# A change to a kernel

A Trainium2 kernel in raw Bass. Each change is traced through the code before it is run; then its result is given, and at the end why.

## The inputs

From the reference program:

~~~python
kernel_name = 'mk_gnn_preln_d4_gnn_r16_56ef97'
~~~

The reference program's inputs, by name, type and shape:

~~~text
x: float32 [3125, 128]
src: int32 [100000]
dst: int32 [100000]
edge_weight: float32 [100000]
L0_gnn_W_msg: float32 [2, 256, 256]
L0_gnn_b_msg: float32 [2, 256]
L0_gnn_W_ih: float32 [2, 384, 256]
L0_gnn_W_hh: float32 [2, 384, 128]
L0_gnn_b_ih: float32 [2, 384]
L0_gnn_b_hh: float32 [2, 384]
L1_gnn_W: float32 [128, 128]
L1_gnn_b: float32 [128]
L2_gnn_W_src: float32 [128, 128]
L2_gnn_b_src: float32 [128]
L2_gnn_W_dst: float32 [128, 128]
L2_gnn_b_dst: float32 [128]
L2_gnn_W_v: float32 [128, 128]
L2_gnn_b_v: float32 [128]
L3_gnn_W1: float32 [128, 128]
L3_gnn_b1: float32 [128]
L3_gnn_W_self: float32 [128, 128]
L3_gnn_W_neigh: float32 [128, 128]
L3_gnn_b_sage: float32 [128]
L3_gnn_W2: float32 [128, 128]
L3_gnn_b2: float32 [128]
~~~

## The kernel

This version passes the check below. Parts that the changes do not touch are left out, as marked.

~~~python
import concourse.bass as bass
from concourse import mybir
from contextlib import ExitStack
N = 3125
E = 100000
P = 128
F = 128
NBR = -(-N // P)
NB = 28
NG = NB // 4
TAIL = N - (NBR - 1) * P
TILE = 128
CT = 4
CE = CT * TILE
NC = 196
R = 4
IT = NC // R
EB = 7
TR = EB * P
FULL = E // TILE
REST = E - FULL * TILE
BIG = 1e30
EPS = 1e-5
NONE = 4096
WIN = 256
NT = -(-E // TILE)
NW = NT // 2
NCH = 7
CW = 512
MC = NCH * CW
X0 = N
PADC = MC - 1
ORDER = [6, 0, 1, 2, 3, 4, 5]
AEV = [2, 1, 3, 4, 5, 6, 7]
GRP = [(b, min(4, NBR - b)) for b in range(0, NBR, 4)]
NQ = NCH * len(GRP)
NTL = NCH * NBR
PAYR = 8
ADJ = NBR * P * MC
def build(nc, a, out):
    f32, bf16, i32 = mybir.dt.float32, mybir.dt.bfloat16, mybir.dt.int32
    ALU, ACT, AX = mybir.AluOpType, mybir.ActivationFunctionType, mybir.AxisListType
    ctx = ExitStack()
    with ctx:
        def sb(name, shape, dt=f32):
            return ctx.enter_context(nc.sbuf_tensor(name, shape, dt))
        def sem(name):
            return ctx.enter_context(nc.semaphore(name))
        def dram(name, shape, dt=f32):
            return nc.dram_tensor(name, shape, dt).ap()
# ... lines 51 to 56 left out
        tab_sv = dram("tab_sv", (NBR * P, 2 * F))
# ... lines 58 to 62 left out
        X = sb("X", [P, NBR, F])
        AH = sb("AH", [P, NBR, 2 * F])
        A = AH[:, :, 0:F]
        H = AH[:, :, F:2 * F]
        V = sb("V", [P, NB, F])
        HTx = sb("HTx", [P, NB * P + 1])
        HT = HTx[:, 0:NB * P]
        AT = V[:, :, :].rearrange("p b c -> p (b c)")
        VT = sb("VT", [P, NB * P])
        NWB = 29
        WT = sb("WT", [P, NWB, P])
        WD = sb("WD", [P, 5, P])
        brow = sb("brow", [1, 512])
        bmcol = sb("bmcol", [P, 2, 2])
        US = sb("US", [P, 2, 2, 3 * P])
# ... lines 78 to 80 left out
        ident = sb("ident", [P, P])
# ... lines 82 to 84 left out
        src_e = sb("src_e", [P, TR])
# ... lines 86 to 96 left out
        nident = sb("nident", [P, P])
# ... lines 98 to 124 left out
        hd = sb("hd", [P, 4])
        hdj = sb("hdj", [P, NCH, 4])
        pay = sb("pay", [P, PAYR, 2, 2])
        place = sb("place", [P, PAYR, 2], i32)
        dup = sb("dup", [P, 2, 2])
        tri = sb("tri", [P, P])
        stage = sb("stage", [P, R, CT], i32)
        G = sb("G", [P, R, CT, 2 * F])
        mring = sb("mring", [P, R, CE], bf16)
        ST = sb("ST", [P, 2, CE])
        OSF = sb("OSF", [P, 2, CT, 2 * F])
        OS = OSF[:, :, :, 0:F]
        RB = sb("RB", [P, 2, CE + 1])
        D01 = sb("D01", [P, 2, 2 * CE])
        GZ = VT[:, 0:R * CE].rearrange("p (s k f) -> p s k f", s=R, f=F)
        HM = VT[:, R * CE:(R + 2) * CE].rearrange("p (s e) -> p s e", s=2)
        DN = HT[:, 0:2 * CE].rearrange("p (s e) -> p s e", s=2)
        sring = HT[:, 2 * CE:4 * CE].bitcast(bf16).rearrange("p (s e) -> p s e", s=R)
        M2 = sb("M2", [P, 2, 2, 512])
        Ee, NV = M2[:, 0, :, :], M2[:, 1, :, :]
# ... lines 145 to 149 left out
        WN = big[:, 0:NWB * P].rearrange("p (b c) -> p b c", c=P)
        EV = big[:, 0:2 * 4 * 256].rearrange("p (s k c) -> p s k c", s=2, c=256)
        TF = M2[:, :, :, :].rearrange("p a b c -> p (a b c)")[:, 0:EB * F].rearrange("p (b f) -> p b f", f=F)
        P_t = V[:, 0:EB, :]
        lead = V[:, EB:2 * EB, :]
        fbc = V[:, 2 * EB:3 * EB, :]
        S_t = V[:, 3 * EB:4 * EB, :]
        rows_i = big[:, 0:NB * TILE].rearrange("p (j e) -> p j e", e=TILE).bitcast(i32)
        junk, head_t = (OSF[:, :, :, :].rearrange("p a b c -> p (a b c)")[:, k * TR:(k + 1) * TR].rearrange("p (b e) -> p b e", e=TILE) for k in range(2))
        src_f, first_t = (D01[:, :, :].rearrange("p a b -> p (a b)")[:, k * TR:(k + 1) * TR].rearrange("p (b e) -> p b e", e=TILE) for k in range(2))
        halves = AH[:, :, :].bitcast(bf16)
        split1, split2 = halves[:, :, 0:F], halves[:, :, F:2 * F]
        off_f = big[:, 0:NT]
        spare = big[:, 784:784 + NT]
        wsp = big[:, 1568:1568 + 2 * NT].bitcast(bf16).rearrange("p (t c) -> p t c", c=4)
        eqs = big[:, 3136:3136 + 512].bitcast(bf16).rearrange("p (s k e) -> p s k e", s=2, k=2)
        eqt = big[:, 3648:3648 + 256].bitcast(bf16).rearrange("p (s k e) -> p s k e", s=2, k=2)
        adj = big[:, 0:4 * 2 * CW].rearrange("p (s c u) -> p s c u", s=4, u=2)
        resid = big[:, 0:NBR * F].rearrange("p (b f) -> p b f", f=F)
        m2 = M2[:, :, :, :].rearrange("p a b c -> p (a b c)")
        dst_t, prev_t, sel = m2[:, 0:784], m2[:, 784:784 + 785], m2[:, 1600:1600 + P]
        onehot = m2[:, 0:4 * CW].rearrange("p (k c) -> p k c", c=CW)
        d01 = D01[:, :, :].rearrange("p a b -> p (a b)")
        col_t, tmp_t = d01[:, 0:784], d01[:, 784:1568]
        xcol_i = ST[:, :, :].rearrange("p a b -> p (a b)")[:, 0:784].bitcast(i32)
        rb = RB[:, :, :].rearrange("p a b -> p (a b)")
        xcols, xrows = rb[:, 0:CW], rb[:, CW:2 * CW].rearrange("p (k f) -> p k f", f=F)
        osf = OSF[:, :, :, :].rearrange("p a b c -> p (a b c)").bitcast(bf16)
        ring = [osf[:, 0:2048], osf[:, 2048:4096], ST[:, :, :].rearrange("p a b -> p (a b)").bitcast(bf16),
                mring[:, :, :].rearrange("p a b -> p (a b)")]
        PS = ctx.enter_context(nc.psum_tensor("PS", [P, 8, 512], f32))
        cleared = sem("cleared")
# ... lines 182 to 208 left out
        mev = sem("mev")
        gr = sem("gr")
        gact = sem("gact")
        gdve = sem("gdve")
        osem = sem("osem")
        zsem = sem("zsem")
        turn = sem("turn")
        staged = sem("staged")
        gath = [sem(f"gath{h}") for h in range(R)]
        scaled = sem("scaled")
        xt = sem("xt")
        scan = sem("scan")
        back = sem("back")
        ev = sem("ev")
        odma = [sem(f"odma{q}") for q in range(2)]
        mld = [sem(f"mld{h}") for h in range(R)]
        ga = sem("ga")
        gv = sem("gv")
        ge = sem("ge")
        gx = sem("gx")
        gfront = sem("gfront")
        gback = sem("gback")
        hm = sem("hm")
        dif = sem("dif")
# ... lines 233 to 239 left out
        gstaged = sem("gstaged")
        ggath = [sem(f"ggath{h}") for h in range(R)]
        zeroed = sem("zeroed")
# ... lines 243 to 269 left out
        SUM = [0, 1, 2, 4]
        BQ, B2 = 0, 384
        adj_v = adj_d[0:ADJ, :].rearrange("(r c) u -> r c u", c=MC)
        def KB(g):
            return min(4, NBR - 4 * g)
        def fori(eng, p, body):
            if p == 0:
                body(0, True)
                with eng.Fori(1, IT) as i:
                    body(i, False)
            else:
                with eng.Fori(0, IT) as i:
                    body(i, False)
        @block.sync
        def _(sp):
# ... lines 285 to 307 left out
            for tile, name in ((dst_i, "dst"), (src_i, "src"), (w_t, "edge_weight")):
                nfull = FULL // P
                sp.dma_start(tile[:, 0:nfull, :], a[name][0:nfull * P * TILE].rearrange("(b p e) -> p b e", p=P, e=TILE)).then_inc(ld, 16)
                sp.dma_start(tile[0:FULL - nfull * P, nfull, :], a[name][nfull * P * TILE:FULL * TILE].rearrange("(p e) -> p e", e=TILE)).then_inc(ld, 16)
                sp.dma_start(tile[FULL - nfull * P:FULL - nfull * P + 1, nfull, 0:REST], a[name][FULL * TILE:E].rearrange("(o e) -> o e", o=1)).then_inc(ld, 16)
# ... lines 313 to 326 left out
            def adj_load(d, n):
                j, b = ORDER[n // NBR], n % NBR
                sp.dma_start(adj[:, n % 4, :, :], adj_v[b * P:(b + 1) * P, j * CW:(j + 1) * CW, :]).then_inc(tld[n % 4], 16)
            def cnt_load(q):
                j, (b0, nb) = ORDER[q // len(GRP)], GRP[q % len(GRP)]
                sp.dma_start(ring[q % 4][:, 0:nb * CW].rearrange("p (b c) -> p b c", c=CW), cnt_d[j, :, b0:b0 + nb, :]).then_inc(cld[q % 4], 16)
            def cnt_store(q):
                j, (b0, nb) = ORDER[q // len(GRP)], GRP[q % len(GRP)]
                sp.wait_ge(cvt, (q // len(GRP)) * NBR + b0 + nb)
                sp.dma_start(cnt_d[j, :, b0:b0 + nb, :], ring[q % 4][:, 0:nb * CW].rearrange("p (b c) -> p b c", c=CW)).then_inc(cnst[q % 4], 16)
# ... lines 337 to 350 left out
            def weight_pass():
                for n in range(NTL):
                    if n >= 4:
                        sp.wait_ge(tdone, n - 3)
                    adj_load(2, n)
            def count_pass(k):
                for c in range(4):
                    sp.wait_ge(cnst[c], 16 * len(range(c, NQ, 4)))
                for q in range(NQ):
                    sp.wait_ge(gdone, (k + 1) * NQ + max(0, q - 3))
                    cnt_load(q)
            def att_pass():
                sp.wait_ge(segst, 16)
                def load(h, c):
                    at = bass.ds(c * CE, CE)
                    sp.dma_start(GZ[:, h, :, :], run_d[at, :].rearrange("(k e) f -> e k f", e=TILE)).then_inc(gld[h], 16)
                    sp.dma_start(mring[:, h, :], cut_d[at].partition_broadcast(P)).then_inc(gld[h], 16)
                    sp.dma_start(sring[:, h, :], seg_d[at].partition_broadcast(P)).then_inc(gld[h], 16)
                def store(q, c):
                    sp.wait_ge(ev, c + 1)
                    sp.dma_start(frac_d[bass.ds(c * CE, CE), :].rearrange("(k e) f -> e k f", e=TILE), OSF[:, q, :, :]).then_inc(odma[q], 16)
                for h in range(R):
                    load(h, h)
                def body(i, first, last):
                    for h in range(R):
                        c = i * R + h
                        if not last:
                            sp.wait_ge(dif, c + 1)
                            load(h, c + R)
                        if not (first and h < 2):
                            store(h % 2, c - 2)
                body(0, True, False)
                with sp.Fori(1, IT - 1) as i:
                    body(i, False, False)
                body(IT - 1, False, True)
                for c in (NC - 2, NC - 1):
                    store(c % 2, c)
# ... lines 388 to 390 left out
            for g in range(NG):
                sp.wait_ge(mev, MEV_L2 + g + 1)
                sp.dma_start(tab_sv[g * 512:g * 512 + KB(g) * P, :].rearrange("(k p) f -> p k f", p=P), EV[:, g % 2, 0:KB(g), :]).then_inc(attst[g % 2], 16)
            sp.dma_start(tab_d[0:NBR * P, :].rearrange("(j p) f -> p j f", p=P), V[:, 0:NBR, :]).then_inc(tabst, 16)
            sp.wait_ge(zsc, 16 * NBR)
# ... lines 396 to 398 left out
            for b in range(nf):
                sp.dma_start(at_tiles[b * P:(b + 1) * P, :], TF[:, b, :]).then_inc(zt, 16)
            sp.dma_start(at_tiles[nf * P:NC * CT, :], TF[0:NC * CT - nf * P, nf, :]).then_inc(zt, 16)
            sp.wait_ge(zt, 16 * (nf + 1))
            att_pass()
# ... lines 404 to 410 left out
        def _(pool):
            pool.memset(ident[:, :], 0.0).then_inc(cst, 1)
            pool.memset(ones[:, :], 1.0).then_inc(cst, 1)
            pool.memset(nident[:, :], 0.0).then_inc(cst2, 1)
            pool.wait_ge(cst2, 1)
            pool.affine_select(out=nident[:, :], in_=nident[:, :], compare_op=ALU.not_equal, fill=-1.0, base=0,
# ... lines 417 to 425 left out
            pool.affine_select(out=tri[:, :], in_=tri[:, :], compare_op=ALU.is_gt, fill=0.0, base=0,
                               pattern=[[1, P]], channel_multiplier=-1).then_inc(cst2, 1)
            pool.iota(iota_c[:, :].bitcast(i32), pattern=[[1, CW]], base=0, channel_multiplier=0).then_inc(cst2, 1)
            pool.wait_ge(cst, 1)
            pool.affine_select(out=ident[:, :], in_=ident[:, :], compare_op=ALU.not_equal, fill=1.0, base=0,
                               pattern=[[-1, P]], channel_multiplier=1).then_inc(cst, 1)
            def rows_of(dest, table, idx, done):
                pool.indirect_dma_start(dest, None, table, bass.IndirectOffsetOnAxis(ap=idx, axis=0)).then_inc(done, 16)
            pool.wait_ge(dpad, 32)
            pool.wait_ge(cg, 1)
# ... lines 436 to 438 left out
            pool.wait_ge(setup, 102)
            pool.iota(spare.bitcast(i32), pattern=[[TILE, NT]], base=ADJ, channel_multiplier=1).then_inc(spr, 1)
            pool.wait_ge(maskst, 48)
            for j in range(NB):
                rows_of(wlast[:, j:j + 1], wsum_d, last_i[:, j:j + 1], wg)
            def scatter():
                pool.wait_ge(filled, 16 * NBR)
                for w in range(NW):
                    s = w % PAYR
                    pool.wait_ge(payd, w + 1)
                    for k in range(2):
                        t = 2 * w + k
                        pool.indirect_dma_start(adj_d, bass.IndirectOffsetOnAxis(ap=place[:, s, k:k + 1], axis=0), pay[:, s, k, :], None).then_inc(sct[s], 16)
            def att_pass():
                pool.wait_ge(mev, MEV_L2 + NG)
                for j in range(NBR):
                    pool.indirect_dma_start(run_d, bass.IndirectOffsetOnAxis(ap=head_i[:, j:j + 1], axis=0), V[:, j, :], None).then_inc(zsc, 16)
                pool.wait_ge(tabst, 16)
                for b in range(EB):
                    rows_of(TF[:, b, :], tab_d, tfirst_i[:, b:b + 1], tfg)
                for q in range(2):
                    pool.wait_ge(attst[q], 16 * ((NG + 1 - q) // 2))
                def body(i, first):
                    for h in range(R):
                        pool.wait_ge(gstaged, i * R + h + 1)
                        pool.sem_inc(turn, 1)
                        for k in range(CT):
                            rows_of(G[:, h, k, :], tab_sv, stage[:, h, k:k + 1], ggath[h])
                fori(pool, 1, body)
            scatter()
            pool.wait_ge(runz, 64)
            att_pass()
            for q in range(2):
                pool.wait_ge(odma[q], 16 * (NC // 2))
            for j in range(NBR):
                rows_of(AH[:, j, :], frac_d, last_i[:, j:j + 1], agg[j // 4])
        @block.tensor
        def _(pe):
            def turn4(bank, blocks):
                for k, b in enumerate(blocks):
                    last = nc.tensor.transpose(PS[:, bank, k * P:(k + 1) * P], b, ident[:, :])
                return last
            state = {"tr": 0}
            def turn_nodes(src):
                for g in range(NG):
                    turn_group(src, g)
            def turn_group(src, g):
                n = state["tr"]
                if n >= 2:
                    pe.wait_ge(tre, n - 1)
                turn4(4 + n % 2, [src(4 * g + k) for k in range(KB(g))]).then_inc(tr, 1)
                state["tr"] += 1
# ... lines 491 to 551 left out
            def merge_pass():
                def keys(w):
                    if w >= 2:
                        pe.wait_ge(eqd, w - 1)
                    for k in range(2):
                        t = 2 * w + k
                        last = nc.tensor.matmul(PS[:, w % 2, k * P:(k + 1) * P], off_f[:, t:t + 1].to_broadcast([P, P]), ident[:, :], start=True, stop=True)
                    last.then_inc(keyed, 1)
                def sums(w):
                    s = w % 2
                    pe.wait_ge(eqd, w + 1)
                    if w >= 2:
                        pe.wait_ge(payd, w - 1)
                    for k in range(2):
                        for m in range(2):
                            nc.tensor.matmul(PS[:, 2 + s, k * 4:(k + 1) * 4], eqs[:, s, m, k * P:(k + 1) * P], wsp[:, 2 * w + m, :], start=m == 0, stop=m == 1)
                    nc.tensor.matmul(PS[:, 2 + s, 8:9], eqt[:, s, 0, :], wsp[:, 2 * w, 3:4], start=True, stop=True)
                    nc.tensor.matmul(PS[:, 2 + s, 9:10], eqs[:, s, 0, P:2 * P], wsp[:, 2 * w, 3:4], start=True, stop=False)
                    nc.tensor.matmul(PS[:, 2 + s, 9:10], eqt[:, s, 1, :], wsp[:, 2 * w, 3:4], start=False, stop=True).then_inc(ddm, 1)
                pe.wait_ge(prep2, 2)
                keys(0)
                for w in range(NW):
                    if w + 1 < NW:
                        keys(w + 1)
                    sums(w)
            def dense_pass(d, tile, after):
                f = {"n": 0}
                def fold(bank, w):
                    f["n"] += 1
                    pe.wait_ge(xrd, d + 1)
                    pe.wait_ge(ohd, NCH * d + f["n"])
                    for k in range(4):
                        last = nc.tensor.matmul(PS[:, bank, 0:w], xrows[:, k, :], onehot[:, k, 0:w], start=False, stop=k == 3, skip_group_check=True)
                    last.then_inc(acc, 1)
# ... lines 586 to 601 left out
            def counts(d, take):
                def tile(ci, b, o):
                    q = ci * len(GRP) + b // 4
                    if d == 0:
                        pe.wait_ge(cvt, ci * NBR + b + 1)
                    elif b % 4 == 0:
                        pe.wait_ge(cld[q % 4], 16 * (take * len(range(q % 4, NQ, 4)) + q // 4 + 1))
                    rhs = ring[q % 4][:, (b % 4) * CW:(b % 4 + 1) * CW]
                    for k, h in enumerate((split1, split2, split3)):
                        last = nc.tensor.matmul(o, h[:, b, :], rhs, start=b == 0 and k == 0, stop=b == NBR - 1 and k == 2, skip_group_check=True)
                    if b == sum(GRP[b // 4]) - 1:
                        last.then_inc(gdone, 1)
                return tile
            def weights(ci, b, o):
                n = ci * NBR + b
                pe.wait_ge(tld[n % 4], 16 * (len(range(n % 4, NTL, 4)) + n // 4 + 1))
                last = nc.tensor.matmul(o, V[:, b, :], adj[:, n % 4, :, 0], start=b == 0, stop=b == NBR - 1, skip_group_check=True)
                last.then_inc(tdone, 1)
            def att_pass():
                pe.wait_ge(cst2, 2)
                def front(i, h, c, young):
                    q = h % 2
                    pe.wait_ge(ggath[h], 64 * i + 64)
                    pe.wait_ge(hm, c + 1)
                    if not young:
                        pe.wait_ge(gfront, GF * (c - 2) + 1)
                    for k in range(CT):
                        o = PS[:, q, k * P:(k + 1) * P]
                        nc.tensor.matmul(o, G[:, h, k, 0:F], ident[:, :], is_transpose=True, start=True, stop=False)
                        last = nc.tensor.matmul(o, GZ[:, h, k, :], HM[:, q, k * P:(k + 1) * P], start=False, stop=True)
                    last.then_inc(ga, 1)
                def values(h, c, young):
                    q = h % 2
                    if not young:
                        pe.wait_ge(gback, GB * (c - 2) + 1)
                    turn4(6 + q, [G[:, h, k, F:2 * F] for k in range(CT)]).then_inc(gv, 1)
                def turn_back(q, c, young):
                    pe.wait_ge(gback, GB * c + GB)
                    if not (young and q == 0):
                        pe.wait_ge(ev, c)
                    turn4(2, [ST[:, q, k * P:(k + 1) * P] for k in range(CT)])
                    turn4(3, [DN[:, q, k * P:(k + 1) * P] for k in range(CT)]).then_inc(back, 1)
                def body(i, first, final):
                    for h in range(R):
                        c, q = i * R + h, h % 2
                        if not (final and h == R - 1):
                            front(i + (h + 1) // R, (h + 1) % R, c + 1, first and h < 1)
                        pe.wait_ge(gfront, GF * c + 3)
                        if not (first and h < 2):
                            pe.wait_ge(gx, c - 1)
                        nc.tensor.matmul(PS[:, 4 + q, :], ident[:, :], RB[:, q, 0:CE], start=True, stop=False)
                        nc.tensor.matmul(PS[:, 4 + q, :], nident[:, :], RB[:, q, 1:CE + 1], start=False, stop=False)
                        nc.tensor.matmul(PS[:, 4 + q, :], identb[:, :], mring[:, h, :], start=False, stop=True).then_inc(dif, 1)
                        if not (final and h == R - 1):
                            values((h + 1) % R, c + 1, first and h < 1)
                        if not (first and h < 2):
                            turn_back(q, c - 2, first)
                front(0, 0, 0, True)
                values(0, 0, True)
                body(0, True, False)
                with pe.Fori(1, IT - 1) as i:
                    body(i, False, False)
                body(IT - 1, False, True)
                for c in (NC - 2, NC - 1):
                    turn_back(c % 2, c, False)
# ... lines 667 to 695 left out
            def product(groups, alternate=True):
                for g in range(NG):
                    if g == 0 or not alternate:
                        if st["mm"]:
                            pe.wait_ge(mev, st["mm"])
                    elif g >= 2:
                        pe.wait_ge(mev, st["mm"] - 1)
                    groups(g).then_inc(mm, 1)
                    st["mm"] += 1
            def xw(g):
                for k in range(KB(g)):
                    last = nc.tensor.matmul(PS[:, 6 + g % 2, k * P:(k + 1) * P], HT[:, g * 512 + k * P:g * 512 + (k + 1) * P], WD[:, 0, :], start=True, stop=True)
                return last
# ... lines 709 to 716 left out
            def qkv(g):
                for k in range(KB(g)):
                    nc.tensor.matmul(PS[:, k, 0:384], HT[:, g * 512 + k * P:g * 512 + (k + 1) * P], WT[:, 26:29, :], start=True, stop=False)
                    last = nc.tensor.matmul(PS[:, k, 0:384], ones[0:1, :], brow[0:1, BQ:BQ + 384], start=False, stop=True)
                return last
# ... lines 722 to 732 left out
            def scale(g):
                n = st["inv"]
                if n >= 2:
                    pe.wait_ge(scl, n - 1)
                for k in range(KB(g)):
                    b = 4 * g + k
                    last = nc.tensor.matmul(PS[:, n % 2, k * P:(k + 1) * P], invdeg[:, b:b + 1].to_broadcast([P, P]), ident[:, :], start=True, stop=True)
                last.then_inc(inv, 1)
                st["inv"] += 1
            dense_pass(3, counts(3, 1), scale)
            pe.wait_ge(scl, NG)
            def hidden(g):
                n = slice(g * 512, g * 512 + KB(g) * P)
                nc.tensor.matmul(PS[:, 6 + g % 2, 0:KB(g) * P], WD[:, 2, :], VT[:, n], start=True, stop=False)
                return nc.tensor.matmul(PS[:, 6 + g % 2, 0:KB(g) * P], WD[:, 3, :], AT[:, n], start=False, stop=True)
            product(hidden)
            pe.wait_ge(mev, st["mm"])
            def last_product(g):
                for k in range(KB(g)):
                    nc.tensor.matmul(PS[:, 6 + g % 2, k * P:(k + 1) * P], HT[:, g * 512 + k * P:g * 512 + (k + 1) * P], WD[:, 4, :], start=True, stop=False)
                    last = nc.tensor.matmul(PS[:, 6 + g % 2, k * P:(k + 1) * P], ones[0:1, :], brow[0:1, B2:B2 + P], start=False, stop=True)
                return last
            product(last_product)
        @block.scalar
        def _(act):
            state = {"tr": 0, "mm": 0, "gr": 0}
            def take(dests):
                for d in dests:
                    n = state["tr"]
                    act.wait_ge(tr, n + 1)
                    nc.scalar.activation(d, PS[:, 4 + n % 2, 0:d.free_size()], ACT.Copy).then_inc(tre, 1)
                    state["tr"] += 1
            def groups(t):
                return [t[:, g * 512:g * 512 + KB(g) * P] for g in range(NG)]
# ... lines 767 to 775 left out
            def ln_sqrt(n):
                act.wait_ge(lnv, n)
                nc.scalar.activation(rstd[:, 0:NBR], tmpn[:, 0:NBR], ACT.Sqrt).then_inc(lns, 1)
            def take_agg(d, cols, raw, after):
                raw()
                nc.scalar.activation(xcols[:, 0:NW], PS[:, 6, X0 - 6 * CW:X0 - 6 * CW + NW], ACT.Copy).then_inc(xev, 1)
                for n, ci in enumerate([1, 0, 2, 3, 4, 5, 6]):
                    j, bank = ORDER[ci], 6 if ci == 0 else 4 + ci % 2
                    act.wait_ge(acc, NCH * d + n + 1)
                    nc.scalar.activation(cols[:, j * CW:j * CW + KB(j) * P], PS[:, bank, 0:KB(j) * P], ACT.Copy).then_inc(aev, 1)
                    if ci == 0:
                        after(ORDER[0])
                    elif ci >= 2:
                        after(ORDER[ci - 1])
                after(ORDER[-1])
            def att_pass():
                def fifth(q, c, young):
                    act.wait_ge(ga, c + 1)
                    if not young:
                        act.wait_ge(gfront, GF * (c - 2) + GF)
                    nc.scalar.activation(Ee[:, q, :], PS[:, q, :], ACT.Copy, scale=0.2).then_inc(ge, 1)
                def take_out(q, c, k):
                    act.wait_ge(back, c + 1)
                    if k is not None:
                        act.wait_ge(odma[q], 16 * k)
                    for b, o in ((2, 0), (3, F)):
                        last = nc.scalar.activation(OSF[:, q, :, o:o + F], PS[:, b, :].rearrange("p (k f) -> p k f", f=F), ACT.Copy)
                    last.then_inc(ev, 1)
                def body(i, first, final):
                    for h in range(R):
                        c, q = i * R + h, h % 2
                        if not (final and h == R - 1):
                            fifth(1 - q, c + 1, first and h < 1)
                        act.wait_ge(dif, c + 1)
                        if not (first and h < 2):
                            act.wait_ge(gback, GB * (c - 2) + GB)
                        nc.scalar.activation(D01[:, q, 0:CE], PS[:, 4 + q, :], ACT.Exp)
                        act.wait_ge(gfront, GF * c + GF)
                        nc.scalar.activation(D01[:, q, CE:2 * CE], D01[:, q, CE:2 * CE], ACT.Exp).then_inc(gx, 1)
                        if first and h >= 2:
                            take_out(q, c - 2, None)
                        elif not first:
                            take_out(q, c - 2, i * 2 + h // 2 - 1)
                fifth(0, 0, True)
                body(0, True, False)
                with act.Fori(1, IT - 1) as i:
                    body(i, False, False)
                body(IT - 1, False, True)
                for c in (NC - 2, NC - 1):
                    take_out(c % 2, c, NC // 2 - 1)
            ln_sqrt(1)
            act.wait_ge(zeroed, 1)
            for b in range(NBR):
                act.dma_start(adj_d[b * P * MC:(b + 1) * P * MC, :].rearrange("(p k c) u -> p k (c u)", p=P, c=CW),
                              rb[:, 0:2 * CW].unsqueeze(1).to_broadcast([P, NCH, 2 * CW])).then_inc(filled, 16)
            for k in range(4):
                act.dma_start(run_z[:, k * 29:(k + 1) * 29, :], rb[:, 0:896].unsqueeze(1).to_broadcast([P, 29, 896])).then_inc(runz, 16)
            for r in range(2):
                take(groups(HT))
# ... lines 835 to 838 left out
                def gates(g):
                    state["gr"] += 1
                    act.wait_ge(gr, state["gr"])
                    if state["gr"] > 1:
                        act.wait_ge(gdve, 2 * (state["gr"] - 1))
                    n = slice(0, KB(g))
                    nc.scalar.activation(rgate.rearrange("p (k c) -> p k c", c=P)[:, n, :], PS[:, n, 0:128], ACT.Sigmoid)
                    nc.scalar.activation(omz.rearrange("p (k c) -> p k c", c=P)[:, n, :], PS[:, n, 128:256], ACT.Sigmoid, scale=-1.0).then_inc(gact, 1)
                    act.wait_ge(gdve, 2 * state["gr"] - 1)
                    nc.scalar.activation(tnh[:, 0:KB(g) * P], cand[:, 0:KB(g) * P], ACT.Tanh).then_inc(gact, 1)
                def raw():
                    if r == 0:
                        act.wait_ge(filled, 16 * NBR)
                        act.wait_ge(runz, 64)
                    act.wait_ge(gdone, NQ * r + len(GRP))
# ... lines 854 to 862 left out
            assert state["mm"] == MEV_L1
            take_agg(2, VT, lambda: act.wait_ge(tdone, NBR), lambda g: None)
            take([A[:, 4 * g:4 * g + KB(g), :] for g in range(NG)])
            ln_sqrt(3)
# ... lines 867 to 882 left out
            take([V[:, 4 * g:4 * g + KB(g), :] for g in range(NG)])
            take_agg(3, AT, lambda: act.wait_ge(gdone, 2 * NQ + len(GRP)), lambda g: None)
            for g in range(NG):
                act.wait_ge(mm, state["mm"] + 1)
# ... lines 887 to 893 left out
        def _(dve):
            chain = {"n": 0}
            def step(ins):
                chain["n"] += 1
                ins.then_inc(nstep, 1)
                dve.wait_ge(nstep, chain["n"])
# ... lines 900 to 903 left out
            v.memset(w_t[:, :, :], 0.0).then_inc(cleared, 2)
            step(v.memset(onesb[:, :], 1.0))
            step(v.memset(bmul[:, :], 1.0))
            step(v.memset(bgate[:, :, :], 0.0))
            step(v.memset(hd_i[:, :], -1))
            v.memset(X[:, NBR - 1:NBR, :], 0.0).then_inc(cleared, 2)
            v.memset(RB[:, :, :], 0.0).then_inc(zeroed, 1)
            step(v.memset(carry[:, 0:1], 0.0))
            step(v.memset(zero[:, :], 0.0))
            dve.wait_ge(cleared, 4)
            dve.wait_ge(ld, 16 * 11)
            v.tensor_copy(src_f, src_i[:, :, :]).then_inc(setup, 1)
            step(v.tensor_copy(dst_f[:, :, :], dst_i[:, :, :]))
# ... lines 917 to 920 left out
            pv = PS[:, :, :].rearrange("p b c -> p (b c)")
            v.tensor_copy(src_e[:, :], pv[:, 0:TR]).then_inc(setup, 3)
            step(v.tensor_copy(identb[:, :], ident[:, :]))
            dve.wait_ge(prevld, 16)
# ... lines 925 to 929 left out
            def bc(t):
                return t[:, 0:NBR].unsqueeze(2).to_broadcast([P, NBR, F])
            def layernorm(n):
                x, c, h = X[:, 0:NBR, :], A[:, 0:NBR, :], H[:, 0:NBR, :]
                step(v.tensor_reduce(mean[:, 0:NBR], x, AX.X, ALU.add))
                step(v.tensor_scalar(mean[:, 0:NBR], mean[:, 0:NBR], 1.0 / F, None, ALU.mult))
                step(v.tensor_tensor(c, x, bc(mean), ALU.subtract))
                step(v.tensor_tensor(h, c, c, ALU.mult))
                step(v.tensor_reduce(tmpn[:, 0:NBR], h, AX.X, ALU.add))
                v.tensor_scalar(tmpn[:, 0:NBR], tmpn[:, 0:NBR], 1.0 / F, EPS, ALU.mult, ALU.add).then_inc(lnv, 1)
                dve.wait_ge(lns, n)
                step(v.reciprocal(rstd[:, 0:NBR], rstd[:, 0:NBR]))
                v.scalar_tensor_tensor(h, c, 0.0, bc(rstd), ALU.max, ALU.mult).then_inc(h_ready, 1)
            layernorm(1)
            step(v.tensor_copy(nval[:, :], nval_i[:, :]))
# ... lines 945 to 950 left out
            step(v.scalar_tensor_tensor(head_t, first_t, 1.0, src_f, ALU.add, ALU.mult))
            v.tensor_scalar(head_t, head_t, -1.0, None, ALU.add).then_inc(segm, 1)
            dve.wait_ge(pst, 2)
            step(v.tensor_copy(w_e[:, :], pv[:, 1024:1024 + TR]))
# ... lines 955 to 982 left out
            step(v.tensor_copy(row[:, 1:NB * P + 1], pv[0:1, 0:NB * P]))
            v.tensor_tensor(degrow[:, :], row[:, 1:NB * P + 1], row[:, 0:NB * P], ALU.subtract).then_inc(setup, 1)
            dve.wait_ge(pst, 7)
            v.tensor_copy(deg[:, :], PS[:, 7, 0:NB]).then_inc(setup, 1)
# ... lines 987 to 1024 left out
            dve.wait_ge(spr, 1)
            step(v.tensor_copy(spare, spare.bitcast(i32)))
            v.tensor_tensor(spare, spare, off_f, ALU.subtract).then_inc(prep2, 1)
            def gathered():
                for g in range(NG):
                    dve.wait_ge(agg[g], 16 * KB(g))
            def stage_ahead(h, tile, done):
                v.tensor_scalar(stage[:, h, :], src_e[:, bass.ds(tile, CT)], 0.0, None, ALU.add).then_inc(done, 1)
            def merge_pass():
                def equal(w):
                    s = w % 2
                    dve.wait_ge(keyed, w + 1)
                    if w >= 2:
                        dve.wait_ge(ddm, w - 1)
                    for m in range(2):
                        key = off_f[:, 2 * w + m:2 * w + m + 1]
                        v.scalar_tensor_tensor(eqt[:, s, m, :], PS[:, s, m * P:(m + 1) * P], key, tri[:, :], ALU.is_equal, ALU.mult)
                        last = v.tensor_scalar(eqs[:, s, m, :], PS[:, s, 0:WIN], key, None, ALU.is_equal)
                    last.then_inc(eqd, 1)
                def payload(w):
                    s = w % PAYR
                    dve.wait_ge(ddm, w + 1)
                    if w >= PAYR:
                        dve.wait_ge(sct[s], 32 * (w // PAYR))
                    sums = PS[:, 2 + w % 2, 0:8].rearrange("p (k c) -> p k c", c=4)
                    v.scalar_tensor_tensor(dup[:, w % 2, :], PS[:, 2 + w % 2, 8:10], 1.0, spare[:, 2 * w:2 * w + 2], ALU.min, ALU.mult).then_inc(dupd, 1)
                    v.tensor_reduce(pay[:, s, :, 0], sums[:, :, 0:3], AX.X, ALU.add)
                    v.tensor_copy(pay[:, s, :, 1], sums[:, :, 3])
                    dve.wait_ge(dupd, w + 1)
                    v.tensor_tensor(place[:, s, :], dup[:, w % 2, :], off_f[:, 2 * w:2 * w + 2], ALU.add).then_inc(payd, 1)
                dve.wait_ge(prep2, 2)
                equal(0)
                for w in range(NW):
                    if w + 1 < NW:
                        equal(w + 1)
                    payload(w)
            def split(h, scratch):
                step(v.tensor_copy(split1, h))
                step(v.tensor_tensor(scratch, h, split1, ALU.subtract))
                step(v.tensor_copy(split2, scratch))
                step(v.tensor_tensor(split3[:, :, :], scratch, split2, ALU.subtract))
                dve.sem_inc(hsr, 1)
            def dense_pass(d, chunk, after):
                def hot(n, j):
                    if d or n:
                        dve.wait_ge(acc, NCH * d + n)
                    for k in range(4):
                        last = v.tensor_scalar(onehot[:, k, :], iota_c[:, :], hdj[:, j, k:k + 1], None, ALU.is_equal)
                    last.then_inc(ohd, 1)
# ... lines 1074 to 1088 left out
            def unzip(ci):
                for b in range(NBR):
                    n, q = ci * NBR + b, ci * len(GRP) + b // 4
                    dve.wait_ge(tld[n % 4], 16 * (n // 4 + 1))
                    if b % 4 == 0 and q >= 4:
                        dve.wait_ge(gdone, q - 3)
                        dve.wait_ge(cnst[q % 4], 16 * (q // 4))
                    pairs = adj[:, n % 4, :, :].rearrange("p c u -> p (c u)").bitcast(bf16).rearrange("p (c u) -> p c u", u=4)
                    v.tensor_copy(ring[q % 4][:, (b % 4) * CW:(b % 4 + 1) * CW], pairs[:, :, 3]).then_inc(cvt, 1)
            def att_pass():
                step(v.memset(ST[:, :, :], 0.0))
                step(v.memset(RB[:, :, :], 0.0))
                dve.wait_ge(tre, TRE_L2)
                dve.wait_ge(mm, MEV_L2 + NG)
                for h in range(R):
                    stage_ahead(h, h * CT, gstaged)
                v.memset(DN, 0.0).then_inc(dn0, 1)
                dve.wait_ge(dn0, 1)
                def heads(i, h, c):
                    dve.wait_ge(gld[h], 48 * i + 48)
                    v.tensor_tensor(HM[:, h % 2, :].rearrange("p (k e) -> p k e", e=TILE),
                                    sring[:, h, :].rearrange("p (k e) -> p k e", e=TILE),
                                    head_e[:, bass.ds(c * CT, CT)].unsqueeze(2).to_broadcast([P, CT, TILE]),
                                    ALU.is_equal).then_inc(hm, 1)
                def weighted(h, c):
                    q = h % 2
                    dve.wait_ge(gx, c + 1)
                    dve.wait_ge(gv, c + 1)
                    v.tensor_tensor(NV[:, q, :], D01[:, q, CE:2 * CE], PS[:, 6 + q, :], ALU.mult).then_inc(gback, 1)
                def denominator(h, c, young, chunk0, final):
                    q = h % 2
                    if not young:
                        dve.wait_ge(back, c - 1)
                    if not chunk0:
                        dve.wait_ge(gback, GB * c)
                    v.tensor_tensor_scan(DN[:, q, :], D01[:, q, 0:CE], D01[:, q, CE:2 * CE], DN[:, 1 - q, CE - 1:CE], ALU.mult, ALU.add).then_inc(gback, 1)
                    if not final:
                        stage_ahead(h, (c + R) * CT, gstaged)
                def numerator(h, c):
                    q = h % 2
                    dve.wait_ge(gback, GB * c + 1)
                    v.tensor_tensor_scan(ST[:, q, :], D01[:, q, 0:CE], NV[:, q, :], ST[:, 1 - q, CE - 1:CE], ALU.mult, ALU.add).then_inc(gback, 1)
                def body(i, first, final):
                    for h in range(R):
                        c, q, hb = i * R + h, h % 2, (h - 1) % R
                        has_back = not (first and h < 1)
                        dve.wait_ge(ge, c + 1)
                        v.tensor_tensor(Ee[:, q, :], PS[:, q, :], Ee[:, q, :], ALU.max).then_inc(gfront, 1)
                        v.tensor_copy(RB[:, q, 0:1], RB[:, 1 - q, CE:CE + 1]).then_inc(gfront, 1)
                        dve.wait_ge(gfront, GF * c + 2)
                        v.tensor_tensor_scan(RB[:, q, 1:CE + 1], mring[:, h, :], Ee[:, q, :], RB[:, q, 0:1], ALU.add, ALU.max).then_inc(gfront, 1)
                        if has_back:
                            weighted(hb, c - 1)
                        dve.wait_ge(gfront, GF * c + 3)
                        v.tensor_tensor(D01[:, q, CE:2 * CE], Ee[:, q, :], RB[:, q, 1:CE + 1], ALU.subtract).then_inc(gfront, 1)
                        if has_back:
                            denominator(hb, c - 1, first and h < 3, first and h < 2, final and h > 0)
                        if not (final and h >= 2):
                            heads(i + (h + 2) // R, (h + 2) % R, c + 2)
                        if has_back:
                            numerator(hb, c - 1)
                heads(0, 0, 0)
                heads(0, 1, 1)
                body(0, True, False)
                with dve.Fori(1, IT - 1) as i:
                    body(i, False, False)
                body(IT - 1, False, True)
                weighted((NC - 1) % R, NC - 1)
                denominator((NC - 1) % R, NC - 1, False, False, True)
                numerator((NC - 1) % R, NC - 1)
            st = {"gr": 0, "inv": 0}
            for r in range(2):
                dve.wait_ge(h_ready, r + 1)
                if r == 0:
                    dve.wait_ge(maskst, 48)
# ... lines 1164 to 1216 left out
            def scale(g):
                n = st["inv"]
                dve.wait_ge(inv, n + 1)
                dve.wait_ge(aev, NCH * 3 + AEV[ORDER.index(g)])
                c = slice(g * 512, g * 512 + KB(g) * P)
                v.tensor_tensor(AT[:, c], AT[:, c], PS[:, n % 2, 0:KB(g) * P], ALU.mult).then_inc(scl, 1)
                st["inv"] += 1
            dense_pass(3, lambda ci: None, scale)
            dve.wait_ge(mev, MEV_L1 + 4 * NG)
            v.tensor_tensor(X[:, r_, :], X[:, r_, :], H[:, r_, :], ALU.add).then_inc(osem, 1)
MEV_L1 = NG
MEV_L2 = NG
TRE_L1 = 8 + 6 * NG
TRE_L2 = 8 + 7 * NG
TRE_H1N = 8 + 9 * NG
GF, GB = 4, 3
_INS = ["x", "src", "dst", "edge_weight", "L0_gnn_W_msg", "L0_gnn_b_msg", "L0_gnn_W_ih", "L0_gnn_W_hh",
        "L0_gnn_b_ih", "L0_gnn_b_hh", "L1_gnn_W", "L1_gnn_b", "L2_gnn_W_src", "L2_gnn_b_src", "L2_gnn_W_dst",
        "L2_gnn_b_dst", "L2_gnn_W_v", "L2_gnn_b_v", "L3_gnn_W1", "L3_gnn_b1", "L3_gnn_W_self",
        "L3_gnn_W_neigh", "L3_gnn_b_sage", "L3_gnn_W2", "L3_gnn_b2"]
def kernel(**inputs):
    import numpy as np
# ... lines 1239 to 1242 left out
    for name in _INS:
        arrays["in_" + name] = np.ascontiguousarray(inputs[name])
        aps[name] = nc.dram_tensor("in_" + name, arrays["in_" + name].shape,
                                   mybir.dt.from_np(arrays["in_" + name].dtype), kind="ExternalInput").ap()
    out = nc.dram_tensor("out", (N, F), mybir.dt.float32, kind="ExternalOutput").ap()
# ... lines 1248 to 1251 left out
~~~

## The check

Each version is built for the chip and then run in the instruction-level simulator with its race detector on. The run must end, and the outputs must be finite and agree with the reference within bounds. A version can fail by a data race, a semaphore race, a deadlock, NaN or inf, wrong values, a read of memory that it has not written, or a refusal by the build. The simulator fills memory that was never written with NaN and refuses most reads of bytes that still belong to an earlier tile.

## Change 1, to the kernel above

~~~diff
--- before.py
+++ after.py
@@ -128,13 +128,12 @@
         place = sb("place", [P, PAYR, 2], i32)
         dup = sb("dup", [P, 2, 2])
         tri = sb("tri", [P, P])
-        stage = sb("stage", [P, R, CT], i32)
         G = sb("G", [P, R, CT, 2 * F])
         mring = sb("mring", [P, R, CE], bf16)
         ST = sb("ST", [P, 2, CE])
         OSF = sb("OSF", [P, 2, CT, 2 * F])
         OS = OSF[:, :, :, 0:F]
-        RB = sb("RB", [P, 2, CE + 1])
+        RB = sb("RB", [P, 2 * CE + 1])
         D01 = sb("D01", [P, 2, 2 * CE])
         GZ = VT[:, 0:R * CE].rearrange("p (s k f) -> p s k f", s=R, f=F)
         HM = VT[:, R * CE:(R + 2) * CE].rearrange("p (s e) -> p s e", s=2)
@@ -157,6 +156,7 @@
         rows_i = big[:, 0:NB * TILE].rearrange("p (j e) -> p j e", e=TILE).bitcast(i32)
         junk, head_t = (OSF[:, :, :, :].rearrange("p a b c -> p (a b c)")[:, k * TR:(k + 1) * TR].rearrange("p (b e) -> p b e", e=TILE) for k in range(2))
         src_f, first_t = (D01[:, :, :].rearrange("p a b -> p (a b)")[:, k * TR:(k + 1) * TR].rearrange("p (b e) -> p b e", e=TILE) for k in range(2))
+        src_n = src_e[:, :].bitcast(i32)
         halves = AH[:, :, :].bitcast(bf16)
         split1, split2 = halves[:, :, 0:F], halves[:, :, F:2 * F]
         off_f = big[:, 0:NT]
@@ -172,7 +172,7 @@
         d01 = D01[:, :, :].rearrange("p a b -> p (a b)")
         col_t, tmp_t = d01[:, 0:784], d01[:, 784:1568]
         xcol_i = ST[:, :, :].rearrange("p a b -> p (a b)")[:, 0:784].bitcast(i32)
-        rb = RB[:, :, :].rearrange("p a b -> p (a b)")
+        rb = RB[:, :]
         xcols, xrows = rb[:, 0:CW], rb[:, CW:2 * CW].rearrange("p (k f) -> p k f", f=F)
         osf = OSF[:, :, :, :].rearrange("p a b c -> p (a b c)").bitcast(bf16)
         ring = [osf[:, 0:2048], osf[:, 2048:4096], ST[:, :, :].rearrange("p a b -> p (a b)").bitcast(bf16),
@@ -212,8 +212,7 @@
         gdve = sem("gdve")
         osem = sem("osem")
         zsem = sem("zsem")
-        turn = sem("turn")
-        staged = sem("staged")
+        carried = sem("carried")
         gath = [sem(f"gath{h}") for h in range(R)]
         scaled = sem("scaled")
         xt = sem("xt")
@@ -458,13 +457,15 @@
                     rows_of(TF[:, b, :], tab_d, tfirst_i[:, b:b + 1], tfg)
                 for q in range(2):
                     pool.wait_ge(attst[q], 16 * ((NG + 1 - q) // 2))
-                def body(i, first):
-                    for h in range(R):
-                        pool.wait_ge(gstaged, i * R + h + 1)
-                        pool.sem_inc(turn, 1)
-                        for k in range(CT):
-                            rows_of(G[:, h, k, :], tab_sv, stage[:, h, k:k + 1], ggath[h])
-                fori(pool, 1, body)
+                pool.wait_ge(gstaged, 1)
+                for c in range(NC):
+                    h = c % R
+                    if c >= R:
+                        pool.wait_ge(ga, c - R + 1)
+                        pool.wait_ge(gv, c - R + 1)
+                    for k in range(CT):
+                        t = c * CT + k
+                        rows_of(G[:, h, k, :], tab_sv, src_n[:, t:t + 1], ggath[h])
             scatter()
             pool.wait_ge(runz, 64)
             att_pass()
@@ -624,7 +625,7 @@
                     pe.wait_ge(ggath[h], 64 * i + 64)
                     pe.wait_ge(hm, c + 1)
                     if not young:
-                        pe.wait_ge(gfront, GF * (c - 2) + 1)
+                        pe.wait_ge(gfront, GF * (c - 2) + 3)
                     for k in range(CT):
                         o = PS[:, q, k * P:(k + 1) * P]
                         nc.tensor.matmul(o, G[:, h, k, 0:F], ident[:, :], is_transpose=True, start=True, stop=False)
@@ -646,11 +647,13 @@
                         c, q = i * R + h, h % 2
                         if not (final and h == R - 1):
                             front(i + (h + 1) // R, (h + 1) % R, c + 1, first and h < 1)
-                        pe.wait_ge(gfront, GF * c + 3)
+                        pe.wait_ge(gfront, GF * c + 2)
+                        if q == 0:
+                            pe.wait_ge(carried, i * (R // 2) + h // 2 + 1)
                         if not (first and h < 2):
-                            pe.wait_ge(gx, c - 1)
-                        nc.tensor.matmul(PS[:, 4 + q, :], ident[:, :], RB[:, q, 0:CE], start=True, stop=False)
-                        nc.tensor.matmul(PS[:, 4 + q, :], nident[:, :], RB[:, q, 1:CE + 1], start=False, stop=False)
+                            pe.wait_ge(gback, GB * (c - 2) + GB)
+                        nc.tensor.matmul(PS[:, 4 + q, :], ident[:, :], RB[:, q * CE:(q + 1) * CE], start=True, stop=False)
+                        nc.tensor.matmul(PS[:, 4 + q, :], nident[:, :], RB[:, q * CE + 1:(q + 1) * CE + 1], start=False, stop=False)
                         nc.tensor.matmul(PS[:, 4 + q, :], identb[:, :], mring[:, h, :], start=False, stop=True).then_inc(dif, 1)
                         if not (final and h == R - 1):
                             values((h + 1) % R, c + 1, first and h < 1)
@@ -792,7 +795,7 @@
                 def fifth(q, c, young):
                     act.wait_ge(ga, c + 1)
                     if not young:
-                        act.wait_ge(gfront, GF * (c - 2) + GF)
+                        act.wait_ge(gfront, GF * (c - 2) + 1)
                     nc.scalar.activation(Ee[:, q, :], PS[:, q, :], ACT.Copy, scale=0.2).then_inc(ge, 1)
                 def take_out(q, c, k):
                     act.wait_ge(back, c + 1)
@@ -807,9 +810,7 @@
                         if not (final and h == R - 1):
                             fifth(1 - q, c + 1, first and h < 1)
                         act.wait_ge(dif, c + 1)
-                        if not (first and h < 2):
-                            act.wait_ge(gback, GB * (c - 2) + GB)
-                        nc.scalar.activation(D01[:, q, 0:CE], PS[:, 4 + q, :], ACT.Exp)
+                        nc.scalar.activation(PS[:, 4 + q, :], PS[:, 4 + q, :], ACT.Exp)
                         act.wait_ge(gfront, GF * c + GF)
                         nc.scalar.activation(D01[:, q, CE:2 * CE], D01[:, q, CE:2 * CE], ACT.Exp).then_inc(gx, 1)
                         if first and h >= 2:
@@ -907,7 +908,7 @@
             step(v.memset(bgate[:, :, :], 0.0))
             step(v.memset(hd_i[:, :], -1))
             v.memset(X[:, NBR - 1:NBR, :], 0.0).then_inc(cleared, 2)
-            v.memset(RB[:, :, :], 0.0).then_inc(zeroed, 1)
+            v.memset(RB[:, :], 0.0).then_inc(zeroed, 1)
             step(v.memset(carry[:, 0:1], 0.0))
             step(v.memset(zero[:, :], 0.0))
             dve.wait_ge(cleared, 4)
@@ -1028,8 +1029,6 @@
             def gathered():
                 for g in range(NG):
                     dve.wait_ge(agg[g], 16 * KB(g))
-            def stage_ahead(h, tile, done):
-                v.tensor_scalar(stage[:, h, :], src_e[:, bass.ds(tile, CT)], 0.0, None, ALU.add).then_inc(done, 1)
             def merge_pass():
                 def equal(w):
                     s = w % 2
@@ -1097,11 +1096,11 @@
                     v.tensor_copy(ring[q % 4][:, (b % 4) * CW:(b % 4 + 1) * CW], pairs[:, :, 3]).then_inc(cvt, 1)
             def att_pass():
                 step(v.memset(ST[:, :, :], 0.0))
-                step(v.memset(RB[:, :, :], 0.0))
+                step(v.memset(RB[:, :], 0.0))
+                step(v.tensor_copy(src_n, src_e[:, :]))
+                dve.sem_inc(gstaged, 1)
                 dve.wait_ge(tre, TRE_L2)
                 dve.wait_ge(mm, MEV_L2 + NG)
-                for h in range(R):
-                    stage_ahead(h, h * CT, gstaged)
                 v.memset(DN, 0.0).then_inc(dn0, 1)
                 dve.wait_ge(dn0, 1)
                 def heads(i, h, c):
@@ -1115,34 +1114,37 @@
                     dve.wait_ge(gx, c + 1)
                     dve.wait_ge(gv, c + 1)
                     v.tensor_tensor(NV[:, q, :], D01[:, q, CE:2 * CE], PS[:, 6 + q, :], ALU.mult).then_inc(gback, 1)
-                def denominator(h, c, young, chunk0, final):
+                def denominator(h, c, young, chunk0):
                     q = h % 2
                     if not young:
                         dve.wait_ge(back, c - 1)
                     if not chunk0:
                         dve.wait_ge(gback, GB * c)
-                    v.tensor_tensor_scan(DN[:, q, :], D01[:, q, 0:CE], D01[:, q, CE:2 * CE], DN[:, 1 - q, CE - 1:CE], ALU.mult, ALU.add).then_inc(gback, 1)
-                    if not final:
-                        stage_ahead(h, (c + R) * CT, gstaged)
+                    v.tensor_tensor_scan(DN[:, q, :], PS[:, 4 + q, :], D01[:, q, CE:2 * CE], DN[:, 1 - q, CE - 1:CE], ALU.mult, ALU.add).then_inc(gback, 1)
                 def numerator(h, c):
                     q = h % 2
                     dve.wait_ge(gback, GB * c + 1)
-                    v.tensor_tensor_scan(ST[:, q, :], D01[:, q, 0:CE], NV[:, q, :], ST[:, 1 - q, CE - 1:CE], ALU.mult, ALU.add).then_inc(gback, 1)
+                    v.tensor_tensor_scan(ST[:, q, :], PS[:, 4 + q, :], NV[:, q, :], ST[:, 1 - q, CE - 1:CE], ALU.mult, ALU.add).then_inc(gback, 1)
                 def body(i, first, final):
                     for h in range(R):
                         c, q, hb = i * R + h, h % 2, (h - 1) % R
                         has_back = not (first and h < 1)
                         dve.wait_ge(ge, c + 1)
-                        v.tensor_tensor(Ee[:, q, :], PS[:, q, :], Ee[:, q, :], ALU.max).then_inc(gfront, 1)
-                        v.tensor_copy(RB[:, q, 0:1], RB[:, 1 - q, CE:CE + 1]).then_inc(gfront, 1)
-                        dve.wait_ge(gfront, GF * c + 2)
-                        v.tensor_tensor_scan(RB[:, q, 1:CE + 1], mring[:, h, :], Ee[:, q, :], RB[:, q, 0:1], ALU.add, ALU.max).then_inc(gfront, 1)
+                        e0 = q * CE
+                        v.tensor_tensor(PS[:, q, :], PS[:, q, :], Ee[:, q, :], ALU.max).then_inc(gfront, 1)
+                        if q == 0:
+                            if not (first and h == 0):
+                                dve.wait_ge(dif, c)
+                            v.tensor_copy(RB[:, 0:1], RB[:, 2 * CE:2 * CE + 1]).then_inc(carried, 1)
+                            dve.wait_ge(carried, i * (R // 2) + h // 2 + 1)
+                        dve.wait_ge(gfront, GF * c + 1)
+                        v.tensor_tensor_scan(RB[:, e0 + 1:e0 + CE + 1], mring[:, h, :], PS[:, q, :], RB[:, e0:e0 + 1], ALU.add, ALU.max).then_inc(gfront, 1)
                         if has_back:
                             weighted(hb, c - 1)
-                        dve.wait_ge(gfront, GF * c + 3)
-                        v.tensor_tensor(D01[:, q, CE:2 * CE], Ee[:, q, :], RB[:, q, 1:CE + 1], ALU.subtract).then_inc(gfront, 1)
+                        dve.wait_ge(gfront, GF * c + 2)
+                        v.tensor_tensor(D01[:, q, CE:2 * CE], PS[:, q, :], RB[:, e0 + 1:e0 + CE + 1], ALU.subtract).then_inc(gfront, 1)
                         if has_back:
-                            denominator(hb, c - 1, first and h < 3, first and h < 2, final and h > 0)
+                            denominator(hb, c - 1, first and h < 3, first and h < 2)
                         if not (final and h >= 2):
                             heads(i + (h + 2) // R, (h + 2) % R, c + 2)
                         if has_back:
@@ -1154,7 +1156,7 @@
                     body(i, False, False)
                 body(IT - 1, False, True)
                 weighted((NC - 1) % R, NC - 1)
-                denominator((NC - 1) % R, NC - 1, False, False, True)
+                denominator((NC - 1) % R, NC - 1, False, False)
                 numerator((NC - 1) % R, NC - 1)
             st = {"gr": 0, "inv": 0}
             for r in range(2):
@@ -1229,7 +1231,7 @@
 TRE_L1 = 8 + 6 * NG
 TRE_L2 = 8 + 7 * NG
 TRE_H1N = 8 + 9 * NG
-GF, GB = 4, 3
+GF, GB = 3, 3
 _INS = ["x", "src", "dst", "edge_weight", "L0_gnn_W_msg", "L0_gnn_b_msg", "L0_gnn_W_ih", "L0_gnn_W_hh",
         "L0_gnn_b_ih", "L0_gnn_b_hh", "L1_gnn_W", "L1_gnn_b", "L2_gnn_W_src", "L2_gnn_b_src", "L2_gnn_W_dst",
         "L2_gnn_b_dst", "L2_gnn_W_v", "L2_gnn_b_v", "L3_gnn_W1", "L3_gnn_b1", "L3_gnn_W_self",
~~~

### Trace

1. The diff, in order.
 - `stage` goes. `RB` becomes `[P, 2 * CE + 1]`, one row instead of two of CE+1, and `rb = RB[:, :]`.
 - `src_n` is an i32 view of `src_e`.
 - Semaphores `turn` and `staged` go; `carried` comes.
 - Pool: the `Fori` becomes 196 unrolled chunks gated by `ga`/`gv`, with indices from `src_n`.
 - PE: `front` waits `GF*(c-2)+3`; the difference matmuls wait `gfront`, `carried` and `gback`, with new RB slices.
 - ACT: `fifth` waits `+1`; the first Exp runs in place in `PS[:, 4 + q]`, without its `gback` wait.
 - DVE: `stage_ahead` goes; `src_e` is converted in place, with one `gstaged`; max, scan and subtract use `PS[:, q]`; both back scans read `PS[:, 4 + q]`. GF becomes 3.

2. Shapes. CE=512, so RB has 1025 columns. `rb[:, CW:2*CW]` ends at 1024 and `rb[:, 0:896]` fits. q=0 uses RB[0:512] and RB[1:513]; q=1 uses RB[512:1024] and RB[513:1025]. All are in bounds. SBUF use falls by the `stage` bytes and one RB column.

3. `src_n`. `step(v.tensor_copy(src_n, src_e[:, :]))` reads f32 and writes i32 at identical 4-byte addresses. Does the 2-port mode break this? The hazard the Trainium skill describes under VectorE perf modes is a partial overlap, where one port overwrites elements the other has yet to read. Here each element's source and destination coincide, so none is overwritten before its own read. All 896 columns were filled by `v.tensor_copy(src_e[:, :], pv[:, 0:TR])`; the gathers use 0..783. `step` waits for completion before `dve.sem_inc(gstaged, 1)`, and Pool waits for 1. No printed line reads `src_e` as float afterwards; the left-out lines could, and are not judged.

4. `gstaged` now fires before DVE's `tre` and `mm` waits. Can Pool overwrite G too early? If `big` lies over G (its definition is left out, though 4096 columns fit), EV is the last printed tenant. Pool first waits `mev >= MEV_L2 + NG`, then `attst[0] >= 64` and `attst[1] >= 48`. NG=7 gives four even and three odd stores, exactly those. EV is written and stored before the first gather, and DVE's own older uses precede `gstaged`.

5. G reuse. Chunk 4 writes G[0] after `ga >= 1` and `gv >= 1`: both PE reads of chunk 0 are complete. Chunk 195 waits 192, covering chunk 191 in slot 3. PE passed `ggath[h] >= 64*i + 64` before raising `ga`, so the next round's increments on `ggath[h]` follow the previous wait. Each round adds 4*16=64. No semaphore race here.

6. gfront counts. Chunk c now adds max (3c+1), scan (3c+2), subtract (3c+3). `copy` moved to `carried`. ACT waits `GF*c+GF` for the subtract before the second Exp, which is right. Difference matmuls wait 3c+2, the scan. All are on one engine in one order.

7. Banks 0/1. ACT reads bank q in `fifth` and raises `ge`; DVE waits `ge >= c+1`, writes the max in place, scans after 3c+1, and subtracts after 3c+2. PE's next write to that bank, `front(c+2)`, waits 3c+3, after the last DVE read. Meanwhile front(c+1) and fifth(c+1) are in the other bank. Ee is now read only by the max, so `fifth(c+2)` waiting 3c+1 suffices. No bank collision.

8. Banks 4/5. PE fills 4+q and raises `dif`; ACT runs Exp in place. The in-place Exp carries no increment: is it finished when DVE reads? DVE's `weighted` waits `gx >= c+1`, attached to ACT's next instruction. The Trainium skill (PSUM) calls ScalarE's queue strict FIFO and says attached updates fire on completion, so `gx` covers the Exp. DVE reads twice, ending at gback 3c+3. PE's chunk c+2 waits `GB*c+GB`, so the removed ACT wait is implied through `dif`. `start=True` on the full bank overwrites ACT's data. Neighbouring chunks use the other bank.

9. RB sharing. Boundary column 512 is written by the even scan and read by PE in even and odd chunks. Chunk 2 writes columns 1..512 while PE chunk 1 reads 512..1024: a race? `dve.wait_ge(dif, c)` with c=2 means chunks 0 and 1 are done. This also protects the copy to column 0. Odd chunk 3 writes 513..1024; its last PE reader was chunk 1, covered by the same wait. PE chunk 2 may be reading 0..512, disjoint from 513. Chunk 194 waits 194 likewise.

10. The carry. The copy reads column 1024, from the previous odd scan, whose completion DVE awaited at `GF*(c-1)+2`. At chunk 0 it reads the memset zero, awaited by `step`. `carried` is 1 at chunk 0, 2 at chunk 2, 98 at chunk 194; both DVE and PE wait `2*i + h//2 + 1`. The odd scan's initial value is column 512, complete before 3c+1.

11. Does `dif` inside DVE close a cycle? DVE at even c needs PE's diff c-1. That needs front(c): `hm >= c+1` (heads in body c-2), `gfront` 3(c-2)+3, and a gather needing only chunk c-4; then gback 3(c-3)+3, issued in body c-2. Before it, values(c-1) needs weighted(c-3), also body c-2. All lie behind DVE's position. ACT's fifth(c) in body c-1 precedes its `dif` wait, and take_out(c-3) needs PE's turn_back(c-3) and SP's store of chunk c-5, both of older chunks. Start: chunk 2 needs dif 2, and PE chunk 1 has no gback wait. Tail: final turn_backs need numerators 194 and 195, issued without a further `dif` wait. No cycle.

12. Legality. Each DVE instruction has one PSUM tensor input: PS with Ee, mring with PS, PS with RB, PS with D01, PS with NV. PSUM outputs are f32. PSUM to ACT to PSUM is legal. The Pool gather uses only SBUF and DRAM.

13. Other rings. `mring[h]` is reloaded after `dif >= c+1`, and `dif` follows the scan through 3c+2. D01's right half is written by subtract c+2 behind its `gfront` wait 3(c+2)+2, raised by a scan that follows weighted(c) and denominator(c) on DVE, and after `gx` of chunk c. DN and ST keep their `back` waits.

14. Weighing. No fault was met. The riskiest new access is the shared column 512, closed by `dve.wait_ge(dif, c)`; next is the early `gstaged`, closed by the `attst` waits. What is left is an unseen reader of `src_e` or a left-out use of a removed name. The forecast is a pass.

Verdict before the run: it passes the check (chance of passing: 85 in 100).

### Result

The version passed the check. It also gave the right result on a Trainium2 chip.

## Why change 1 passed

A near version failed with a data race:

~~~text
RaceCondition: Single-core race (core 0)
WRITE(RB) without proper synchronization with prior op READ(RB) which is PE instruction #5531, but this WRITE is only synchronized with PE instructions through #5530.
Prior Instruction I-14441 :  PE Matmult wait:S[gfront]>=5 out=[dt.float32@PS_set+2560:[[4096, 128], [1, 512]]] in=[dt.float32@RB_set+512:[[1025, 128], [1, 512]], dt.float32@ident_set:[[128, 128], [1, 128]]] start_tensor_calc=True stop_tensor_calc=False tile_size=(128, 128) tile_position=(0, 0) 
[cut]
~~~

From that version to this one:

~~~diff
--- before.py
+++ after.py
@@ -1134,4 +1134,6 @@
                         v.tensor_tensor(PS[:, q, :], PS[:, q, :], Ee[:, q, :], ALU.max).then_inc(gfront, 1)
                         if q == 0:
+                            if not (first and h == 0):
+                                dve.wait_ge(dif, c)
                             v.tensor_copy(RB[:, 0:1], RB[:, 2 * CE:2 * CE + 1]).then_inc(carried, 1)
                             dve.wait_ge(carried, i * (R // 2) + h // 2 + 1)
~~~

The easiest place to break is the shared RB row. Column 512 is the last output of every even scan and the first input of every odd chunk's `ident` matmul. Here DVE executes `dve.wait_ge(dif, c)` at each even chunk after the first. At chunk 2 it needs `dif` 2, raised by the last difference matmul of chunk 1.

The near version lacks that wait. Its message names a PE read starting at RB column 512, output at 2560 = 5 × 512 (bank 5), waiting `gfront>=5` = 3·1+2: chunk 1's `ident` matmul over columns 512..1023. The writer is cut; it is likely chunk 2's scan, which writes 1..512. The carry copy writes only column 0.

The missing edge also fits by count. At chunk 2 DVE has `ge >= 3`, which rests on `ga` 3, the end of `front` for chunk 2. PE issues that just before chunk 1's difference matmuls, so DVE is ordered through #5530 and not through the next one, #5531.

The old kernel had a separate RB row per parity, so chunk 2's scan never touched the row chunk 1 was reading.

The deciding rule is in the message: a write must be ordered after the earlier read. The code supplies that order through `dif`.

The trace in hindsight. The forecast was right. Step 9 decided it: it asked whether chunk 2's write of 1..512 meets chunk 1's read at column 512 and closed this with `dve.wait_ge(dif, c)`, the very line the near version lacks. Step 11 then checked that this wait closes no cycle.

Recounted: `carried` reaches 98 at chunk 194, Pool waits 192 at chunk 195, `attst` waits 64 and 48.

Step 4's overlap of `big` and G was conditional on a left-out definition. Step 3 left unseen readers of `src_e` open, and step 14 added left-out uses of removed names. The pass and the right result on the chip settle that neither spoils this version.

To carry over. When two alternating buffers are merged so that they share a boundary column, check that the producer that writes the shared column waits for the consumer's reads of the neighbouring half, and that a semaphore it waits on is raised after those reads and not just before them.
